# A change to a kernel

A Trainium2 kernel in raw Bass. Each change is traced through the code before it is run; then its result is given, and at the end why.

## The inputs

From the reference program:

~~~python
kernel_name = 'mk_macaron_d1_jaxref_r8_9c7f76'
~~~

The reference program's inputs, by name, type and shape:

~~~text
L0_attn_hidden_states: float32 [16, 256, 128]
L0_attn_attention_mask: int32 [4, 512]
L0_attn_Wk: float32 [128, 128]
L0_attn_bk: float32 [128]
L0_attn_Wka: float32 [128, 128]
L0_attn_bka: float32 [128]
L0_attn_Wv: float32 [128, 128]
L0_attn_bv: float32 [128]
L0_attn_gamma: float32 [128]
L0_attn_beta: float32 [128]
L0_ffn_w1_w: float32 [512, 128]
L0_ffn_w1_s: float32 [512]
L0_ffn_w2_w: float32 [512, 128]
L0_ffn_w2_s: float32 [512]
L0_ffn_h1_w: float32 [512, 512]
L0_ffn_h1_s: float32 [512]
L0_ffn_h2_w: float32 [512, 512]
L0_ffn_h2_s: float32 [512]
L0_ffn_w3_w: float32 [128, 512]
L0_ffn_w3_s: float32 [128]
~~~

## The kernel

This version passes the check below. Parts that the changes do not touch are left out, as marked.

~~~python
from contextlib import ExitStack
import concourse.bass as bass
from concourse import mybir
P = 128
F32 = mybir.dt.float32
F32R = mybir.dt.float32r
I32 = mybir.dt.int32
U16 = mybir.dt.uint16
ALU = mybir.AluOpType
ACT = mybir.ActivationFunctionType
AX_X = mybir.AxisListType.X
TOK = 512
SUB = TOK // P
ACT_Z = 2
EPS = 1e-5
WARM_UP = 10
VEC = {"s1": (0, 4), "s2": (4, 4), "sh1": (8, 4), "sh2": (12, 4), "s3": (16, 1),
       "gamma": (17, 1), "beta": (18, 1), "bk": (19, 1), "bka": (20, 1), "bv": (21, 1)}
NVEC = 22
START = {
    "PE": (
        "",
        "t p1.0 p1.1 p1.2 p1.3 flag:sum",
    ),
    "ACT": (
        "zwait z",
        "t bits:h1.3 tanh.0 bits:h2.0 tanh.1 high1.0 bits:h2.1 tanh.2 high1.1 bits:h2.3 tanh.3 high1.2 high1.3",
    ),
    "DVE": (
        "stats aggr veps bits:w1 norm",
        "bits:w2 vec:scales t bits:h1.0 bits:h1.1 bits:h1.2 gate.0 up.0 gate.1 up.1 bits:h2.2 gate.2 up.2 bits:w3 "
        "flag:raise flag:copy gate.3 up.3 low1.3 stats aggr veps",
    ),
}
FIRST_STEP = {
    "PE": "p2a.0 p2a.1 p2b.0 p2b.1 p2.2 p2.3 t p1.0 p1.1 p3.0 p1.2 p3.1 p1.3 p3.2 p3.3",
    "ACT": "gelu2.0 high2.0 gelu2.1 high2.1 1:zwait 1:z gelu2.2 high2.2 t gelu2.3 tanh.0 high2.3 tanh.1 high1.0 "
           "gelu3.0 high1.1 tanh.2 high3.0 gelu3.1 tanh.3 high1.2 high3.1 zwait z gelu3.2 high1.3 high3.2 gelu3.3 "
           "high3.3",
    "DVE": "low2.0 1:norm low2.1 low2.2 t stats low2.3 aggr veps gate.0 up.0 gate.1 up.1 low1.0 low1.1 gate.2 up.2 "
           "low3.0 gate.3 up.3 low1.2 norm low3.1 low1.3 low3.2 low3.3",
}
ORDER = {
    "PE": (
        "p2.0 p2.1 t p2.2 p1.0 p1.1 p2.3 a:t p1.2 p4 p1.3 a:keys p3.0 p3.1 dt a:logits p3.2 p3.3",
        "t p2.0 p2.1 p1.0 p1.1 p4 p2.2 a:values p2.3 b:t dt p1.2 p1.3 a:dt p3.0 b:keys p3.1 p3.2 p3.3 "
        "b:logits",
# ... lines 48 to 50 left out
    "ACT": (
        "gelu2.0 t high2.0 gelu2.1 high2.1 a:zwait gelu2.2 tanh.0 a:z high2.2 tanh.1 gelu2.3 a:t tanh.2 "
        "high1.0 zwait high2.3 high1.1 z tanh.3 high1.2 p4 a:keys gelu3.0 high1.3 high3.0 gelu3.1 a:logits "
        "high3.1 gelu3.2 gelu3.3 high3.2 high3.3",
        "t b:zwait gelu2.0 gelu2.1 b:z high2.0 tanh.0 high2.1 gelu2.2 p4 tanh.1 high2.2 gelu2.3 high1.0 b:t "
        "high1.1 high2.3 tanh.2 tanh.3 b:keys gelu3.0 high1.2 gelu3.1 high3.0 high3.1 high1.3 gelu3.2 "
        "high3.2 zwait gelu3.3 high3.3 b:logits z",
        "gelu2.0 p4 high2.0 gelu2.1 t high2.1 tanh.0 gelu2.2 high2.2 tanh.1 gelu2.3 high1.0 high2.3 high1.1 "
        "tanh.2 gelu3.0 high3.0 tanh.3 gelu3.1 high3.1 high1.2 gelu3.2 high3.2 high1.3 gelu3.3 zwait "
        "high3.3 z",
        "gelu2.0 t gelu2.1 high2.0 high2.1 tanh.0 gelu2.2 high2.2 gelu2.3 high2.3 tanh.1 tanh.2 high1.0 "
# ... lines 62 to 78 left out
POOL_FIRST = 3
AHEAD = {"stats": 2, "aggr": 2, "veps": 2, "norm": 2, "zwait": 2, "z": 2, "t": 1, "p1": 1, "tanh": 1, "gate": 1,
         "up": 1, "high1": 1, "low1": 1, "p4": -1, "dt": -1}
def macaron_block(nc, x, w1t, w2t, h1t, h2t, w3t, wkt, wkat, wvt, vecs, out, seq):
    D = wkt.shape[0]
    ntok = x.shape[1] // D * P
    HID = w1t.shape[1]
    MC = HID // P
    NT = ntok // TOK
    NB = ntok // P
    SCALE = float(D) ** -0.5
    assert D == P and TOK % seq == 0
    with ExitStack() as ctx:
        def sb(name, shape, dt=F32):
            return ctx.enter_context(nc.sbuf_tensor(name, shape, dt))
        def bank(name):
            return ctx.enter_context(nc.psum_tensor(name, [P, TOK], F32))
        def sem(name):
            return ctx.enter_context(nc.semaphore(name))
# ... lines 98 to 100 left out
        raw = {n: sb(f"raw_{n}", [P, k * m]) for n, (k, m) in names.items()}
        whi = {n: sb(f"hi_{n}", [P, k * m], F32R) for n, (k, m) in names.items()}
        wk = sb("wk", [P, D])
        wka = sb("wka", [P, D])
        wv = sb("wv", [P, D])
        ident = sb("ident", [P, P])
        seen = {(n, k): sb(f"seen_{n}_{k}", [P, HID]) for n, k in (("h1", 3), ("h2", 0), ("h2", 1), ("h2", 3))}
        z = sb("z", [P, TOK])
        xn_first = sb("xn_first", [P, TOK])
        xn_hi = sb("xn_hi", [P, TOK], F32R)
        xn_lo = sb("xn_lo", [P, TOK], F32R)
        tanh_b = [sb(f"tanh_{i}", [P, TOK]) for i in range(2)]
        gate_b = [sb(f"gate_{i}", [P, TOK]) for i in range(2)]
        full1 = [sb(f"full1_{i}", [P, TOK]) for i in range(2)]
        full23 = [sb(f"full23_{i}", [P, TOK]) for i in range(2)]
        act_hi = {n: sb(f"act{n}_hi", [P, MC, TOK], F32R) for n in (1, 2, 3)}
        act_lo = {n: sb(f"act{n}_lo", [P, MC, TOK], F32R) for n in (1, 2, 3)}
        delta = sb("delta", [P, TOK])
        adelta = sb("adelta", [P, TOK])
        h_t = sb("h_t", [P, TOK])
        keys = sb("keys", [P, TOK])
        kw = sb("kw", [P, TOK])
        csum = sb("csum", [P, TOK])
        rcsum = sb("rcsum", [P, TOK])
# ... lines 125 to 127 left out
        ones = sb("ones", [P, seq])
        vec = sb("vec", [P, NVEC])
        half = sb("half", [P, SUB])
        s1_half = sb("s1_half", [P, MC])
        s12_half = sb("s12_half", [P, MC])
        s3_half = sb("s3_half", [P, 1])
        bka_s = sb("bka_s", [P, 1])
        parts = [(n, k) for n in ("w1", "w2", "h1", "h2", "w3") for k in range(MC if n[0] == "h" else 1)]
        bits = sb("bits", [P, len(parts)])
        inexact = sb("inexact", [P, 1])
        flag_i = sb("flag_i", [P, 1], I32)
        stats = sb("stats", [P, SUB, 6])
        mv = sb("mv", [P, SUB, 2])
        veps = sb("veps", [P, SUB])
        fence = sb("fence", [P, 1])
        primed = sb("primed", [P, 1])
        neg_mean = sb("neg_mean", [P, SUB])
        rstd = sb("rstd", [P, SUB])
        nmr = sb("nmr", [P, SUB])
        gate_ps = [bank(f"gate_ps{i}") for i in range(2)]
        up_ps = [bank(f"up_ps{i}") for i in range(2)]
        hid_ps = [bank(f"hid_ps{i}") for i in range(2)]
        y_ps = bank("y_ps")
        xt_ps = bank("xt_ps")
        s_x0, s_x1t, s_xr, s_vec, s_w1, s_w2, s_w3, s_watt, s_out = (
            sem(n) for n in ("s_x0", "s_x1t", "s_xr", "s_vec", "s_w1", "s_w2", "s_w3", "s_watt", "s_out"))
        s_x0_half = sem("s_x0_half")
        s_h1 = [sem(f"s_h1_{k}") for k in range(MC)]
        s_h2 = [sem(f"s_h2_{k}") for k in range(MC)]
        s_const = sem("s_const")
        s_small = sem("s_small")
        s_whi = {n: sem(f"s_whi_{n}") for n in names}
        s_bits = sem("s_bits")
        s_inexact = sem("s_inexact")
        s_bn, s_mv, s_ve, s_pow, s_z, s_t = (sem(n) for n in ("s_bn", "s_mv", "s_ve", "s_pow", "s_z", "s_t"))
        s_nmr, s_za, s_t_half = sem("s_nmr"), sem("s_za"), sem("s_t_half")
        s_xhi, s_xlo = sem("s_xhi"), sem("s_xlo")
        s_fps = sem("s_fps")
        s_flag = sem("s_flag")
        s_gp, s_p1, s_tanh, s_gate, s_full1 = (sem(n) for n in ("s_gp", "s_p1", "s_tanh", "s_gate", "s_full1"))
        s_p = {n: sem(f"s_p{n}") for n in (2, 3)}
        s_gelu = {n: sem(f"s_gelu{n}") for n in (2, 3)}
        s_hi = {n: sem(f"s_hi{n}") for n in (1, 2, 3)}
        s_lo = {n: sem(f"s_lo{n}") for n in (1, 2, 3)}
        s_p4, s_delta, s_dt, s_x1 = (sem(n) for n in ("s_p4", "s_delta", "s_dt", "s_x1"))
        s_ht, s_key, s_keysb, s_att, s_kw, s_val = (
            sem(n) for n in ("s_ht", "s_key", "s_keysb", "s_att", "s_kw", "s_val"))
        s_cs, s_rc, s_wg, s_wgk, s_pool, s_adelta, s_at, s_x2 = (
            sem(n) for n in ("s_cs", "s_rc", "s_wg", "s_wgk", "s_pool", "s_adelta", "s_at", "s_x2"))
        def act_z(t):
            return 1 if isinstance(t, int) and t == 0 else ACT_Z
        def loaded(n, k):
            return {"w1": s_w1, "w2": s_w2, "w3": s_w3, "h1": s_h1[k], "h2": s_h2[k]}[n]
        def part(of, n, k):
            return of[n][:, k * HID:(k + 1) * HID]
        def col(name, m=0):
            return vec[:, VEC[name][0] + m:VEC[name][0] + m + 1]
        def wblk(parts, name, k, m):
            n = names[name][1]
            return parts[name][:, k * n + m * P:k * n + (m + 1) * P]
        def xblk(t, j):
            return x_sb[:, bass.ds(t * TOK + j * P, P)]
        def gate_home(T, m):
            return y_ps if isinstance(T, int) and (T, m) == (0, 2) else gate_ps[m % 2]
        def up_home(T, m):
            return hid_ps[1] if isinstance(T, int) and (T, m) == (0, 2) else up_ps[m % 2]
        def low_halves(n, k):
            return part(raw, n, k).bitcast(U16).rearrange("p (c two) -> p c two", two=2)[:, :, 0]
        block = ctx.enter_context(nc.Block())
        @block.sync
        def _(eng):
            def xload(t0, t1, s):
                eng.dma_start(x_sb[:, t0 * TOK:t1 * TOK], x[:, t0 * TOK:t1 * TOK]).then_inc(s, 16)
            eng.dma_start(x_sb[:, 0:TOK // 2], x[:, 0:TOK // 2]).then_inc(s_x0, 16)
            eng.dma_start(raw["w1"][:, :], w1t).then_inc(s_w1, 16)
            for k in (0, 2):
                eng.dma_start(part(raw, "h1", k), h1t[:, k * HID:(k + 1) * HID]).then_inc(s_h1[k], 16)
            xload(1, 2, s_x1t)
            for k in range(MC):
                eng.dma_start(part(raw, "h2", k), h2t[:, k * HID:(k + 1) * HID]).then_inc(s_h2[k], 16)
            eng.dma_start(raw["w3"][:, :], w3t).then_inc(s_w3, 16)
            eng.wait_ge(s_h2[MC - 1], 16)
            eng.wait_ge(s_w3, 16)
            xload(2, NT, s_xr)
            for dst, src in ((wk, wkt), (wka, wkat), (wv, wvt)):
                eng.dma_start(dst[:, :], src).then_inc(s_watt, 16)
            with eng.Fori(0, NT) as t:
                eng.wait_ge(s_x1, t + (NT + 1))
                eng.dma_start(out[:, bass.ds(t * TOK, TOK)],
                              x_sb[:, bass.ds(t * TOK + NT * TOK, TOK)]).then_inc(s_out, 16)
            eng.wait_ge(s_out, 16 * NT)
        @block.gpsimd
        def _(eng):
            for s in (s_adelta, s_x2, s_wgk, s_za):
                eng.sem_inc(s, 1)
            eng.memset(ident[:, :], 0.0).then_inc(s_const, 1)
            eng.memset(ones[:, :], 1.0).then_inc(s_const, 1)
            eng.memset(half[:, :], -0.5).then_inc(s_const, 1)
            eng.wait_ge(s_const, 3)
            eng.affine_select(out=ident[:, :], in_=ident[:, :], compare_op=ALU.not_equal, fill=1.0,
                              base=0, pattern=[[-1, P]], channel_multiplier=1).then_inc(s_const, 1)
            def norm(n):
                eng.wait_ge(s_ve, n + 1)
                eng.wait_ge(s_za, n + 1)
                eng.tensor_tensor(rstd[:, :], veps[:, :], half[:, :], ALU.pow).then_inc(s_pow, 1)
                eng.wait_ge(s_pow, n + 1)
                eng.tensor_tensor(nmr[:, :], neg_mean[:, :], rstd[:, :], ALU.mult).then_inc(s_nmr, 1)
            def hi(n, k):
                eng.wait_ge(loaded(n, k), 16)
                eng.tensor_copy(part(whi, n, k), part(raw, n, k)).then_inc(s_whi[n], 1)
            def low1(m):
                eng.wait_ge(s_hi[1], m + 1)
                eng.tensor_tensor(act_lo[1][:, m, :], full1[m % 2][:, :], act_hi[1][:, m, :].bitcast(F32),
                                  ALU.subtract).then_inc(s_lo[1], 1)
            norm(0)
            for k in range(MC):
                hi("h1", k)
            hi("w1", 0)
            hi("w2", 0)
            hi("h2", 0)
            for m in range(POOL_FIRST):
                low1(m)
                hi("h2", m + 1)
            norm(1)
            hi("w3", 0)
            with eng.Fori(2, 3 * NT) as n:
                norm(n)
        GROUP, ATT = 3, 2
        FIRST = 2
        LOOPS = NT // ATT
        assert FIRST + GROUP * LOOPS + 2 == 2 * NT
        def schedule(engine, emit, start):
            def step(i, order, L):
                for item in order.split():
                    which, _, stage = item.rpartition(":")
                    stage, _, chunk = stage.partition(".")
                    chunk = int(chunk) if chunk else None
                    if which in ("hi", "bits", "flag", "vec"):
                        emit(which, chunk, stage, L)
                    elif which.isdigit():
                        emit(stage, chunk, int(which), L)
                    elif which and L is not None:
                        emit("att_" + stage, chunk, ATT * L + "ab".index(which), L)
                    elif not which:
                        t = i + AHEAD.get(stage, 0)
                        if not isinstance(t, int) or 0 <= t < 2 * NT:
                            emit(stage, chunk, t, L)
            eng, orders = {"PE": nc.tensor, "ACT": nc.scalar, "DVE": nc.vector}[engine], ORDER[engine]
            if start:
                step(-2, START[engine][0], None)
                step(-1, START[engine][1], None)
                return
            step(0, FIRST_STEP[engine], None)
            for i in range(1, FIRST):
                step(i, orders[GROUP], None)
            with eng.Fori(0, LOOPS) as L:
                for s in range(GROUP):
                    step(GROUP * L + (FIRST + s), orders[s], L)
            for i in range(2 * NT - 2, 2 * NT + 1):
                step(i, orders[GROUP], None)
        class Uses:
            def __init__(self, start, per_loop):
                self.n, self.per_loop, self.loop_base = start, per_loop, None
            def peek(self, L):
                if L is not None and self.loop_base is None:
                    self.loop_base = self.n
                if L is None and self.loop_base is not None:
                    assert self.n == self.loop_base + self.per_loop
                    self.n, self.loop_base = self.n + (LOOPS - 1) * self.per_loop, None
                return self.n if L is None else L * self.per_loop + self.n
            def next(self, L):
                n = self.peek(L)
                self.n += 1
                return n
        @block.tensor
        def _(eng):
            def products(ps, blocks, done, general, first=True, last=True):
                seq_ = []
                for name, k, m, hi, lo in blocks:
                    for a, ready in (hi, lo):
                        if general:
                            seq_.append((wblk(raw, name, k, m), a.bitcast(F32), ready))
                        else:
                            seq_.append((wblk(whi, name, k, m), a, ready))
                for n, (w, a, ready) in enumerate(seq_):
                    if ready is not None:
                        eng.wait_ge(*ready)
                    mm = eng.matmul(ps, w, a, start=(first and n == 0), stop=(last and n == len(seq_) - 1))
                if done is not None:
                    mm.then_inc(done, 1)
            def layer(n, T, k, wait):
                c = MC * T + k + 1
                return ((act_hi[n][:, k, :], (s_hi[n], c) if wait else None),
                        (act_lo[n][:, k, :], (s_lo[n], c) if wait else None))
            def transpose4(dst, src, done, js=range(SUB)):
                for j in js:
                    mm = eng.transpose(dst[:, j * P:(j + 1) * P], src[:, j * P:(j + 1) * P], ident[:, :])
                mm.then_inc(done, 1)
            def p1(T, m, general):
                c = MC * T + m
                if isinstance(T, int) and T == 1 and m == 0:
                    eng.wait_ge(s_whi["w1"], 1)
                    eng.wait_ge(s_whi["w2"], 1)
                if isinstance(T, int) and (T, m) == (1, 0):
                    eng.wait_ge(s_full1, 1)
                else:
                    eng.wait_ge(s_full1, c - 1)
                hi, lo = (xn_hi[:, :], (s_xhi, T + 1)), (xn_lo[:, :], (s_xlo, T + 1))
                if m > 0:
                    hi, lo = (hi[0], None), (lo[0], None)
                products(gate_ps[m % 2][:, :], [("w1", 0, m, hi, lo)], s_gp, general)
                products(up_ps[m % 2][:, :], [("w2", 0, m, (hi[0], None), (lo[0], None))], s_p1, general)
            def p1_first(m):
                if m == 0:
                    eng.wait_ge(s_w1, 16)
                    eng.wait_ge(s_w2, 16)
                    eng.wait_ge(s_xhi, 1)
                    eng.wait_ge(s_xlo, 1)
                if m == 3:
                    eng.wait_ge(s_full1, 2)
                eng.matmul(gate_home(0, m)[:, :], wblk(raw, "w1", 0, m), xn_first[:, :], start=True,
                           stop=True).then_inc(s_gp, 1)
                eng.matmul(up_home(0, m)[:, :], wblk(raw, "w2", 0, m), xn_first[:, :], start=True,
                           stop=True).then_inc(s_p1, 1)
            def p23(n, T, m, general, ks=range(MC)):
                prev, w = (1, "h1") if n == 2 else (2, "h2")
                first, last = ks[0] == 0, ks[-1] == MC - 1
                if isinstance(T, int) and T == 0 and m == 0 and first:
                    eng.wait_ge(s_whi[w], MC)
                if isinstance(T, int) and (n, T, m) == (2, 0, 1) and first:
                    eng.wait_ge(s_full1, 3)
                if not first:
                    pass
                elif n == 2 and m < 2:
                    if not (isinstance(T, int) and T == 0):
                        eng.wait_ge(s_gelu[3], MC * T - MC + m + 3)
                elif n == 3 and m < 2:
                    eng.wait_ge(s_gelu[2], MC * T + m + 3)
                else:
                    eng.wait_ge(s_gelu[n], MC * T + m - 1)
                products(hid_ps[m % 2][:, :], [(w, k, m, *layer(prev, T, k, wait=(m == 0))) for k in ks],
                         s_p[n] if last else None, general, first, last)
            def flag_sum():
                eng.wait_ge(s_inexact, 1)
                eng.matmul(hid_ps[0][0:1, 0:1], inexact[:, 0:1], ones[:, 0:1], start=True, stop=True).then_inc(s_fps, 1)
            def stages(general, transposed, xt_reader):
                norms = Uses(transposed, GROUP + ATT)
                last = {"xt": xt_reader, "y": [(s_gate, 3)], "inside": False}
                def free(bank, reader):
                    for s, n in last[bank]:
                        eng.wait_ge(s, n)
                    last[bank] = [reader]
                def emit(stage, chunk, t, L):
                    if L is not None and not last["inside"]:
                        last.update(xt=[(s_xlo, GROUP * L + FIRST), (s_adelta, ATT * L + 1)],
                                    y=[(s_x1, GROUP * L + (FIRST - 1)), (s_x2, ATT * L + 1)], inside=True)
                    if L is None and last["inside"]:
                        last.update(xt=[(s_xlo, 2 * NT - 1), (s_adelta, NT + 1)],
                                    y=[(s_x1, 2 * NT - 3), (s_x2, NT + 1)], inside=False)
                    if stage == "flag":
                        flag_sum()
                    elif stage == "p1" and isinstance(t, int) and t == 0:
                        p1_first(chunk)
                    elif stage == "p1":
                        p1(t, chunk, general)
                    elif stage in ("p2a", "p2b"):
                        p23(2, t, chunk, general, range(0, 2) if stage == "p2a" else range(2, MC))
                    elif stage in ("p2", "p3"):
                        p23(int(stage[1]), t, chunk, general)
                    elif stage in ("t", "att_t"):
                        n = norms.next(L)
                        eng.wait_ge(s_z, n + 1)
                        eng.wait_ge(s_za, n + 2)
                        free("xt", (s_xlo if stage == "t" else s_ht, t + 1))
                        if isinstance(t, int) and t == 0:
                            transpose4(xt_ps, z, s_t, range(0, SUB // 2))
                            transpose4(y_ps, z, s_t_half, range(SUB // 2, SUB))
                        else:
                            transpose4(xt_ps, z, s_t)
                    elif stage == "p4":
                        if isinstance(t, int) and t == 0:
                            eng.wait_ge(s_whi["w3"], 1)
                        free("y", (s_delta, t + 1))
                        products(y_ps[:, :], [("w3", k, 0, *layer(3, t, k, wait=True)) for k in range(MC)],
                                 s_p4, general)
                    elif stage == "dt":
                        free("y", (s_x1, t + 1))
                        transpose4(y_ps, delta, s_dt)
                    elif stage == "att_keys":
                        free("xt", (s_keysb, t + 1))
                        eng.wait_ge(s_watt, 48)
                        eng.matmul(xt_ps[:, :], wk[:, :], h_t[:, :], start=True, stop=True).then_inc(s_key, 1)
                    elif stage == "att_logits":
                        free("xt", (s_kw, t + 1))
                        eng.matmul(xt_ps[:, :], wka[:, :], keys[:, :], start=True, stop=True).then_inc(s_att, 1)
                    elif stage == "att_values":
                        free("xt", (s_adelta, t + 2))
                        eng.matmul(xt_ps[:, :], wv[:, :], h_t[:, :], start=True, stop=True).then_inc(s_val, 1)
                    elif stage == "att_dt":
                        eng.wait_ge(s_adelta, t + 2)
                        free("y", (s_x2, t + 2))
                        transpose4(y_ps, adelta, s_at)
                return emit
            eng.wait_ge(s_const, 4)
            for _ in range(WARM_UP):
                eng.matmul(y_ps[0:1, 0:seq], ones[:, 0:1], ones[:, :], start=True, stop=True)
            schedule("PE", stages(False, 0, []), True)
            with eng.register("flag") as flag:
                eng.wait_ge(s_flag, 1)
                eng.reg_load(flag, flag_i[0:1, 0:1])
                with eng.If_eq(flag, 0):
                    schedule("PE", stages(False, 1, [(s_xhi, 1), (s_xlo, 1)]), False)
                with eng.Else():
                    schedule("PE", stages(True, 1, [(s_xhi, 1), (s_xlo, 1)]), False)
        @block.scalar
        def _(eng):
            eng.dma_start(x_sb[:, TOK // 2:TOK], x[:, TOK // 2:TOK]).then_inc(s_x0_half, 16)
            eng.dma_start(raw["w2"][:, :], w2t).then_inc(s_w2, 16)
            eng.dma_start(vec[:, :], vecs).then_inc(s_vec, 16)
            for k in (1, 3):
                eng.dma_start(part(raw, "h1", k), h1t[:, k * HID:(k + 1) * HID]).then_inc(s_h1[k], 16)
            eng.wait_ge(s_const, 3)
            eng.activation(primed[:, :], half[:, 0:1], ACT.Gelu)
            def hi(n, k):
                eng.wait_ge(loaded(n, k), 16)
                eng.activation(part(whi, n, k), part(raw, n, k), ACT.Copy).then_inc(s_whi[n], 1)
            def tanh(T, m):
                c = MC * T + m
                if isinstance(T, int) and c == 0:
                    eng.wait_ge(s_small, 4)
                eng.wait_ge(s_gp, c + 1)
                if not (isinstance(T, int) and c < 2):
                    eng.wait_ge(s_gate, c - 1)
                eng.activation(tanh_b[m % 2][:, :], gate_home(T, m)[:, :], ACT.Tanh,
                               scale=s1_half[:, m:m + 1]).then_inc(s_tanh, 1)
            def high1(T, m):
                eng.wait_ge(s_full1, MC * T + m + 1)
                eng.activation(act_hi[1][:, m, :], full1[m % 2][:, :], ACT.Copy).then_inc(s_hi[1], 1)
            def gelu(n, T, m):
                eng.wait_ge(s_p[n], MC * T + m + 1)
                if n == 2 and m < 2:
                    if not (isinstance(T, int) and T == 0):
                        eng.wait_ge(s_lo[3], MC * T - MC + m + 3)
                elif n == 3 and m < 2:
                    eng.wait_ge(s_lo[2], MC * T + m + 3)
                else:
                    eng.wait_ge(s_lo[n], MC * T + m - 1)
                eng.activation(full23[m % 2][:, :], hid_ps[m % 2][:, :], ACT.Gelu,
                               scale=col("sh1" if n == 2 else "sh2", m)).then_inc(s_gelu[n], 1)
            def high23(n, T, m):
                eng.wait_ge(s_gelu[n], MC * T + m + 1)
                eng.activation(act_hi[n][:, m, :], full23[m % 2][:, :], ACT.Copy).then_inc(s_hi[n], 1)
            def or_bits(n, k):
                eng.wait_ge(loaded(n, k), 16)
                q = parts.index((n, k))
                eng.activation(seen[n, k][:, :], low_halves(n, k), ACT.Copy, accum_out=bits[:, q:q + 1]).then_inc(s_bits, 1)
            def z_blocks(t):
                for j in range(act_z(t)):
                    zz = eng.activation(z[:, j * P:(j + 1) * P], xblk(t, j), ACT.Identity, bias=nmr[:, j:j + 1],
                                        scale=rstd[:, j:j + 1])
                zz.then_inc(s_za, 1)
            norms, z_norms = Uses(0, GROUP + ATT), Uses(0, GROUP + ATT)
            def emit(stage, chunk, t, L):
                if stage == "hi":
                    hi(t, chunk or 0)
                elif stage == "bits":
                    or_bits(t, chunk or 0)
                elif stage == "tanh":
                    tanh(t, chunk)
                elif stage == "high1":
                    high1(t, chunk)
                elif stage in ("zwait", "att_zwait"):
                    n = z_norms.next(L)
                    eng.wait_ge(s_nmr, n + 1)
                    if not isinstance(n, int) or n > 0:
                        eng.wait_ge(s_t, n)
                elif stage in ("z", "att_z"):
                    z_blocks(t)
                elif stage in ("gelu2", "gelu3"):
                    gelu(int(stage[-1]), t, chunk)
                elif stage in ("high2", "high3"):
                    high23(int(stage[-1]), t, chunk)
                elif stage == "p4":
                    eng.wait_ge(s_p4, t + 1)
                    eng.activation(delta[:, :], y_ps[:, :], ACT.Copy, scale=s3_half[:, 0:1]).then_inc(s_delta, 1)
                elif stage == "t":
                    eng.wait_ge(s_t, norms.next(L) + 1)
                    if isinstance(t, int) and t == 0:
                        eng.activation(xn_first[:, 0:TOK // 2], xt_ps[:, 0:TOK // 2], ACT.Copy).then_inc(s_xhi, 1)
                    else:
                        eng.activation(xn_hi[:, :], xt_ps[:, :], ACT.Copy).then_inc(s_xhi, 1)
                elif stage == "att_t":
                    eng.wait_ge(s_t, norms.next(L) + 1)
                    eng.activation(h_t[:, :], xt_ps[:, :], ACT.Identity, bias=col("beta"),
                                   scale=col("gamma")).then_inc(s_ht, 1)
                elif stage == "att_keys":
                    eng.wait_ge(s_key, t + 1)
                    eng.wait_ge(s_wgk, t + 1)
                    eng.activation(keys[:, :], xt_ps[:, :], ACT.Identity, bias=col("bk")).then_inc(s_keysb, 1)
                elif stage == "att_logits":
                    eng.wait_ge(s_att, t + 1)
                    eng.activation(kw[:, :], xt_ps[:, :], ACT.Exp, bias=bka_s[:, 0:1],
                                   scale=SCALE).then_inc(s_kw, 1)
            schedule("ACT", emit, True)
            schedule("ACT", emit, False)
        @block.vector
        def _(eng):
            def scales():
                eng.wait_ge(s_vec, 16)
                eng.tensor_scalar(s1_half[:, :], vec[:, 0:MC], 0.5, None, ALU.mult).then_inc(s_small, 1)
                eng.tensor_scalar(s3_half[:, :], col("s3"), 0.5, None, ALU.mult).then_inc(s_small, 1)
                eng.tensor_scalar(bka_s[:, :], col("bka"), SCALE, None, ALU.mult).then_inc(s_small, 1)
                eng.wait_ge(s_small, 3)
                eng.tensor_tensor(s12_half[:, :], s1_half[:, :], vec[:, 4:4 + MC], ALU.mult).then_inc(s_small, 1)
            def or_bits(n, k):
                eng.wait_ge(loaded(n, k), 16)
                q = parts.index((n, k))
                eng.tensor_reduce(bits[:, q:q + 1], low_halves(n, k), AX_X, ALU.max).then_inc(s_bits, 1)
            def raise_flag():
                eng.wait_ge(s_bits, len(parts))
                eng.tensor_reduce(inexact[:, :], bits[:, :], AX_X, ALU.max).then_inc(s_inexact, 1)
            def copy_flag():
                eng.wait_ge(s_fps, 1)
                eng.tensor_copy(flag_i[0:1, :], hid_ps[0][0:1, 0:1]).then_inc(s_flag, 1)
            def norm_stats(t):
                for j in range(SUB):
                    if isinstance(t, int) and (t, j) == (0, SUB // 2):
                        eng.wait_ge(s_x0_half, 16)
                    eng.bn_stats(stats[:, j, :], xblk(t, j)).then_inc(s_bn, 1)
            def norm_aggr(n):
                eng.wait_ge(s_bn, SUB * n + SUB)
                eng.memset(fence[:, :], 0.0)
                for j in range(SUB):
                    eng.bn_aggr(mv[:, j, :], stats[:, j, :]).then_inc(s_mv, 1)
            def norm_veps(n, a, b):
                eng.wait_ge(s_mv, SUB * n + SUB)
                eng.tensor_scalar(neg_mean[:, :], mv[:, :, 0], -1.0, None, ALU.mult)
                eng.tensor_scalar(veps[:, :], mv[:, :, 1], a, b, ALU.mult, ALU.add).then_inc(s_ve, 1)
            def norm_apply(n, t):
                if isinstance(n, int) and n == 0:
                    eng.wait_ge(s_pow, 1)
                else:
                    eng.wait_ge(s_nmr, n + 1)
                    eng.wait_ge(s_t, n)
                for j in range(act_z(t), SUB):
                    zz = eng.tensor_scalar(z[:, j * P:(j + 1) * P], xblk(t, j), mv[:, j, 0:1], rstd[:, j:j + 1],
                                           ALU.subtract, ALU.mult)
                zz.then_inc(s_z, 1)
            def gate(T, m):
                c = MC * T + m
                eng.wait_ge(s_tanh, c + 1)
                if not (isinstance(T, int) and c < 2):
                    eng.wait_ge(s_full1, c - 1)
                eng.scalar_tensor_tensor(gate_b[m % 2][:, :], tanh_b[m % 2][:, :], 1.0, gate_home(T, m)[:, :],
                                         ALU.add, ALU.mult).then_inc(s_gate, 1)
            def up(T, m):
                c = MC * T + m
                eng.wait_ge(s_gate, c + 1)
                eng.wait_ge(s_p1, c + 1)
                if not (isinstance(T, int) and c < 2):
                    eng.wait_ge(s_lo[1], c - 1)
                eng.scalar_tensor_tensor(full1[m % 2][:, :], up_home(T, m)[:, :], s12_half[:, m:m + 1],
                                         gate_b[m % 2][:, :], ALU.mult, ALU.mult).then_inc(s_full1, 1)
            def low(n, T, m):
                eng.wait_ge(s_hi[n], MC * T + m + 1)
                if n == 1 and isinstance(T, int) and T == 0:
                    eng.wait_ge(s_lo[1], POOL_FIRST)
                full = full1 if n == 1 else full23
                eng.tensor_tensor(act_lo[n][:, m, :], full[m % 2][:, :], act_hi[n][:, m, :].bitcast(F32),
                                  ALU.subtract).then_inc(s_lo[n], 1)
            def batches():
                return [slice(b * seq, (b + 1) * seq) for b in range(TOK // seq)]
            norms = {stage: Uses(0, GROUP + ATT) for stage in ("aggr", "veps", "norm")}
            x2_adds = Uses(0, ATT)
            def emit(stage, chunk, t, L):
                if stage == "bits":
                    or_bits(t, chunk or 0)
                elif stage == "flag":
                    (raise_flag if t == "raise" else copy_flag)()
                elif stage == "vec":
                    scales()
                elif stage == "stats":
                    if L is None and t == 0:
                        eng.wait_ge(s_x0, 16)
                    elif L is None and t == 1:
# ... lines 613 to 626 left out
                    norm_veps(norms["veps"].next(L), 1.0, EPS)
                elif stage == "att_veps":
                    norm_veps(norms["veps"].next(L), 1.0 + EPS, EPS * EPS)
# ... lines 630 to 674 left out
                                             ALU.add, ALU.mult).then_inc(s_adelta, 1)
                elif stage == "att_dt":
                    x2_adds.next(L)
                    eng.wait_ge(s_at, t + 1)
                    eng.tensor_tensor(x_sb[:, bass.ds(t * TOK + NT * TOK, TOK)], x_sb[:, bass.ds(t * TOK, TOK)],
                                      y_ps[:, :], ALU.add).then_inc(s_x2, 1)
            schedule("DVE", emit, True)
            schedule("DVE", emit, False)
def kernel(**inputs):
    import numpy as _np
    import concourse.bacc as _bacc
    from concourse import mybir as _mybir
    from concourse.bass_utils import run_bass_kernel_spmd as _run
    def get(n):
        return _np.asarray(inputs[n])
    X = get("L0_attn_hidden_states")
    nb, seq, D = X.shape
    def blocks(a):
        return _np.ascontiguousarray(a.reshape(-1, P, a.shape[1]).transpose(1, 0, 2).reshape(P, -1))
    arrays = {"x": blocks(X.reshape(nb * seq, D))}
    for n, src in (("w1t", "L0_ffn_w1_w"), ("w2t", "L0_ffn_w2_w"), ("h1t", "L0_ffn_h1_w"), ("h2t", "L0_ffn_h2_w"),
                   ("w3t", "L0_ffn_w3_w"), ("wkt", "L0_attn_Wk"), ("wkat", "L0_attn_Wka"), ("wvt", "L0_attn_Wv")):
        arrays[n] = blocks(get(src).T)
    cols = [get(f"L0_ffn_{n}_s").reshape(-1, P).T for n in ("w1", "w2", "h1", "h2", "w3")]
    cols += [get(f"L0_attn_{n}").reshape(1, P).T for n in ("gamma", "beta", "bk", "bka", "bv")]
    arrays["vecs"] = _np.ascontiguousarray(_np.concatenate(cols, axis=1))
    nc = _bacc.Bacc("TRN2", target_bir_lowering=False, num_devices=1)
    args = [nc.dram_tensor(n, a.shape, _mybir.dt.from_np(a.dtype), kind="ExternalInput").ap()
            for n, a in arrays.items()]
    out = nc.dram_tensor("out", arrays["x"].shape, F32, kind="ExternalOutput").ap()
    macaron_block(nc, *args, out, seq)
    r = _run(nc, [arrays], core_ids=[0])
    return r.results[0]["out"].reshape(P, -1, D).transpose(1, 0, 2).reshape(nb, seq, D)
~~~

## The check

Each version is built for the chip and then run in the instruction-level simulator with its race detector on. The run must end, and the outputs must be finite and agree with the reference within bounds. A version can fail by a data race, a semaphore race, a deadlock, NaN or inf, wrong values, a read of memory that it has not written, or a refusal by the build. The simulator fills memory that was never written with NaN and refuses most reads of bytes that still belong to an earlier tile. The race detector takes semaphore waits and drains, with what follows from them, as order. Queue order serves between TensorE's matmuls and transposes, except in the row-tile case below; on another engine it does not order a compute instruction's write after an earlier compute instruction's read, whatever the distance. It also counts as data races, when nothing orders them, two engines on one PSUM bank and 32-partition quadrant, reads included; two matmuls from different row tiles of one tiling mode into one bank and quadrant; and two Pool instructions in which different Q7 cores both read or both write the same 16 partitions, the cores being counted from each operand's start partition. A wait on an engine's compute instruction covers its earlier compute instructions. Most reads of SBUF or PSUM bytes last written under another tensor's name are refused, padding included.

## Change 1, to the kernel above

~~~diff
--- before.py
+++ after.py
@@ -13,32 +13,32 @@
 SUB = TOK // P
 ACT_Z = 2
 EPS = 1e-5
-WARM_UP = 10
+WARM_UP = 7
 VEC = {"s1": (0, 4), "s2": (4, 4), "sh1": (8, 4), "sh2": (12, 4), "s3": (16, 1),
        "gamma": (17, 1), "beta": (18, 1), "bk": (19, 1), "bka": (20, 1), "bv": (21, 1)}
 NVEC = 22
 START = {
     "PE": (
         "",
-        "t p1.0 p1.1 p1.2 p1.3 flag:sum",
+        "t p1.0 p1.1 flag:sum1 p1.2 p1.3",
     ),
     "ACT": (
         "zwait z",
-        "t bits:h1.3 tanh.0 bits:h2.0 tanh.1 high1.0 bits:h2.1 tanh.2 high1.1 bits:h2.3 tanh.3 high1.2 high1.3",
+        "t bits:h1.3 bits:h1.2 tanh.0 bits:h2.0 tanh.1 zwait z high1.0 tanh.2 high1.1 tanh.3 high1.2 1:t high1.3",
     ),
     "DVE": (
         "stats aggr veps bits:w1 norm",
-        "bits:w2 vec:scales t bits:h1.0 bits:h1.1 bits:h1.2 gate.0 up.0 gate.1 up.1 bits:h2.2 gate.2 up.2 bits:w3 "
-        "flag:raise flag:copy gate.3 up.3 low1.3 stats aggr veps",
+        "bits:w2 vec:scales t bits:h1.0 bits:h1.1 stats aggr veps flag:raise1 gate.0 up.0 flag:copy1 gate.1 up.1 "
+        "norm gate.2 up.2 gate.3 up.3 1:t low1.3",
     ),
 }
+SECOND_LAYER = "p2a.0 t p2a.1 p2b.0 p2b.1 p2c.0 p2c.1 p1.0 p2d.0 p2d.1 p2.2 p1.1 flag:sum2 p2.3"
 FIRST_STEP = {
-    "PE": "p2a.0 p2a.1 p2b.0 p2b.1 p2.2 p2.3 t p1.0 p1.1 p3.0 p1.2 p3.1 p1.3 p3.2 p3.3",
-    "ACT": "gelu2.0 high2.0 gelu2.1 high2.1 1:zwait 1:z gelu2.2 high2.2 t gelu2.3 tanh.0 high2.3 tanh.1 high1.0 "
-           "gelu3.0 high1.1 tanh.2 high3.0 gelu3.1 tanh.3 high1.2 high3.1 zwait z gelu3.2 high1.3 high3.2 gelu3.3 "
-           "high3.3",
-    "DVE": "low2.0 1:norm low2.1 low2.2 t stats low2.3 aggr veps gate.0 up.0 gate.1 up.1 low1.0 low1.1 gate.2 up.2 "
-           "low3.0 gate.3 up.3 low1.2 norm low3.1 low1.3 low3.2 low3.3",
+    "PE": "p1.2 p3.0 p3.1 p1.3 p3.2 p3.3",
+    "ACT": "bits:h2.1 tanh.0 gelu2.0 high2.0 gelu2.1 high2.1 high1.0 gelu2.2 tanh.1 high2.2 high1.1 gelu2.3 high2.3 "
+           "tanh.2 gelu3.0 high1.2 high3.0 tanh.3 gelu3.1 high3.1 high1.3 zwait z gelu3.2 high3.2 gelu3.3 high3.3",
+    "DVE": "bits:h2.2 gate.0 up.0 low2.0 bits:h2.3 low2.1 low1.0 bits:w3 flag:raise2 low2.2 flag:copy2 gate.1 up.1 "
+           "low1.1 low2.3 stats gate.2 up.2 aggr veps low3.0 low1.2 gate.3 up.3 low3.1 norm low1.3 low3.2 low3.3",
 }
 ORDER = {
     "PE": (
@@ -104,7 +104,7 @@
         wka = sb("wka", [P, D])
         wv = sb("wv", [P, D])
         ident = sb("ident", [P, P])
-        seen = {(n, k): sb(f"seen_{n}_{k}", [P, HID]) for n, k in (("h1", 3), ("h2", 0), ("h2", 1), ("h2", 3))}
+        seen = {(n, k): sb(f"seen_{n}_{k}", [P, HID]) for n, k in (("h1", 2), ("h1", 3), ("h2", 0), ("h2", 1))}
         z = sb("z", [P, TOK])
         xn_first = sb("xn_first", [P, TOK])
         xn_hi = sb("xn_hi", [P, TOK], F32R)
@@ -134,8 +134,8 @@
         bka_s = sb("bka_s", [P, 1])
         parts = [(n, k) for n in ("w1", "w2", "h1", "h2", "w3") for k in range(MC if n[0] == "h" else 1)]
         bits = sb("bits", [P, len(parts)])
-        inexact = sb("inexact", [P, 1])
-        flag_i = sb("flag_i", [P, 1], I32)
+        inexact = sb("inexact", [P, 2])
+        flag_i = sb("flag_i", [P, 2], I32)
         stats = sb("stats", [P, SUB, 6])
         mv = sb("mv", [P, SUB, 2])
         veps = sb("veps", [P, SUB])
@@ -157,7 +157,7 @@
         s_const = sem("s_const")
         s_small = sem("s_small")
         s_whi = {n: sem(f"s_whi_{n}") for n in names}
-        s_bits = sem("s_bits")
+        s_bits = {n: sem(f"s_bits_{n}") for n in names}
         s_inexact = sem("s_inexact")
         s_bn, s_mv, s_ve, s_pow, s_z, s_t = (sem(n) for n in ("s_bn", "s_mv", "s_ve", "s_pow", "s_z", "s_t"))
         s_nmr, s_za, s_t_half = sem("s_nmr"), sem("s_za"), sem("s_t_half")
@@ -200,9 +200,9 @@
                 eng.dma_start(x_sb[:, t0 * TOK:t1 * TOK], x[:, t0 * TOK:t1 * TOK]).then_inc(s, 16)
             eng.dma_start(x_sb[:, 0:TOK // 2], x[:, 0:TOK // 2]).then_inc(s_x0, 16)
             eng.dma_start(raw["w1"][:, :], w1t).then_inc(s_w1, 16)
-            for k in (0, 2):
-                eng.dma_start(part(raw, "h1", k), h1t[:, k * HID:(k + 1) * HID]).then_inc(s_h1[k], 16)
+            eng.dma_start(part(raw, "h1", 0), h1t[:, 0:HID]).then_inc(s_h1[0], 16)
             xload(1, 2, s_x1t)
+            eng.dma_start(part(raw, "h1", 2), h1t[:, 2 * HID:3 * HID]).then_inc(s_h1[2], 16)
             for k in range(MC):
                 eng.dma_start(part(raw, "h2", k), h2t[:, k * HID:(k + 1) * HID]).then_inc(s_h2[k], 16)
             eng.dma_start(raw["w3"][:, :], w3t).then_inc(s_w3, 16)
@@ -240,15 +240,17 @@
                 eng.tensor_tensor(act_lo[1][:, m, :], full1[m % 2][:, :], act_hi[1][:, m, :].bitcast(F32),
                                   ALU.subtract).then_inc(s_lo[1], 1)
             norm(0)
+            eng.wait_ge(s_z, 1)
             for k in range(MC):
                 hi("h1", k)
             hi("w1", 0)
             hi("w2", 0)
+            norm(1)
             hi("h2", 0)
             for m in range(POOL_FIRST):
                 low1(m)
-                hi("h2", m + 1)
-            norm(1)
+            for k in range(1, MC):
+                hi("h2", k)
             hi("w3", 0)
             with eng.Fori(2, 3 * NT) as n:
                 norm(n)
@@ -256,7 +258,7 @@
         FIRST = 2
         LOOPS = NT // ATT
         assert FIRST + GROUP * LOOPS + 2 == 2 * NT
-        def schedule(engine, emit, start):
+        def schedule(engine, emit, part):
             def step(i, order, L):
                 for item in order.split():
                     which, _, stage = item.rpartition(":")
@@ -273,9 +275,12 @@
                         if not isinstance(t, int) or 0 <= t < 2 * NT:
                             emit(stage, chunk, t, L)
             eng, orders = {"PE": nc.tensor, "ACT": nc.scalar, "DVE": nc.vector}[engine], ORDER[engine]
-            if start:
+            if part == "start":
                 step(-2, START[engine][0], None)
                 step(-1, START[engine][1], None)
+                return
+            if part == "second":
+                step(0, SECOND_LAYER, None)
                 return
             step(0, FIRST_STEP[engine], None)
             for i in range(1, FIRST):
@@ -367,12 +372,16 @@
                     eng.wait_ge(s_gelu[n], MC * T + m - 1)
                 products(hid_ps[m % 2][:, :], [(w, k, m, *layer(prev, T, k, wait=(m == 0))) for k in ks],
                          s_p[n] if last else None, general, first, last)
-            def flag_sum():
-                eng.wait_ge(s_inexact, 1)
-                eng.matmul(hid_ps[0][0:1, 0:1], inexact[:, 0:1], ones[:, 0:1], start=True, stop=True).then_inc(s_fps, 1)
+            def flag_sum(layers):
+                eng.wait_ge(s_inexact, layers)
+                if layers == 2:
+                    eng.wait_ge(s_gate, 3)
+                home = hid_ps[0] if layers == 1 else y_ps
+                eng.matmul(home[0:1, 0:1], inexact[:, layers - 1:layers], ones[:, 0:1], start=True,
+                           stop=True).then_inc(s_fps, 1)
             def stages(general, transposed, xt_reader):
                 norms = Uses(transposed, GROUP + ATT)
-                last = {"xt": xt_reader, "y": [(s_gate, 3)], "inside": False}
+                last = {"xt": xt_reader, "y": [(s_flag, 2)], "inside": False}
                 def free(bank, reader):
                     for s, n in last[bank]:
                         eng.wait_ge(s, n)
@@ -385,13 +394,13 @@
                         last.update(xt=[(s_xlo, 2 * NT - 1), (s_adelta, NT + 1)],
                                     y=[(s_x1, 2 * NT - 3), (s_x2, NT + 1)], inside=False)
                     if stage == "flag":
-                        flag_sum()
+                        flag_sum(int(t[-1]))
                     elif stage == "p1" and isinstance(t, int) and t == 0:
                         p1_first(chunk)
                     elif stage == "p1":
                         p1(t, chunk, general)
-                    elif stage in ("p2a", "p2b"):
-                        p23(2, t, chunk, general, range(0, 2) if stage == "p2a" else range(2, MC))
+                    elif stage in ("p2a", "p2b", "p2c", "p2d"):
+                        p23(2, t, chunk, general, ["abcd".index(stage[-1])])
                     elif stage in ("p2", "p3"):
                         p23(int(stage[1]), t, chunk, general)
                     elif stage in ("t", "att_t"):
@@ -431,14 +440,20 @@
             eng.wait_ge(s_const, 4)
             for _ in range(WARM_UP):
                 eng.matmul(y_ps[0:1, 0:seq], ones[:, 0:1], ones[:, :], start=True, stop=True)
-            schedule("PE", stages(False, 0, []), True)
+            schedule("PE", stages(False, 0, []), "start")
             with eng.register("flag") as flag:
                 eng.wait_ge(s_flag, 1)
                 eng.reg_load(flag, flag_i[0:1, 0:1])
                 with eng.If_eq(flag, 0):
-                    schedule("PE", stages(False, 1, [(s_xhi, 1), (s_xlo, 1)]), False)
+                    schedule("PE", stages(False, 1, [(s_xhi, 1), (s_xlo, 1)]), "second")
                 with eng.Else():
-                    schedule("PE", stages(True, 1, [(s_xhi, 1), (s_xlo, 1)]), False)
+                    schedule("PE", stages(True, 1, [(s_xhi, 1), (s_xlo, 1)]), "second")
+                eng.wait_ge(s_flag, 2)
+                eng.reg_load(flag, flag_i[0:1, 1:2])
+                with eng.If_eq(flag, 0):
+                    schedule("PE", stages(False, 2, [(s_xlo, 2)]), "rest")
+                with eng.Else():
+                    schedule("PE", stages(True, 2, [(s_xlo, 2)]), "rest")
         @block.scalar
         def _(eng):
             eng.dma_start(x_sb[:, TOK // 2:TOK], x[:, TOK // 2:TOK]).then_inc(s_x0_half, 16)
@@ -480,7 +495,7 @@
             def or_bits(n, k):
                 eng.wait_ge(loaded(n, k), 16)
                 q = parts.index((n, k))
-                eng.activation(seen[n, k][:, :], low_halves(n, k), ACT.Copy, accum_out=bits[:, q:q + 1]).then_inc(s_bits, 1)
+                eng.activation(seen[n, k][:, :], low_halves(n, k), ACT.Copy, accum_out=bits[:, q:q + 1]).then_inc(s_bits[n], 1)
             def z_blocks(t):
                 for j in range(act_z(t)):
                     zz = eng.activation(z[:, j * P:(j + 1) * P], xblk(t, j), ACT.Identity, bias=nmr[:, j:j + 1],
@@ -528,8 +543,8 @@
                     eng.wait_ge(s_att, t + 1)
                     eng.activation(kw[:, :], xt_ps[:, :], ACT.Exp, bias=bka_s[:, 0:1],
                                    scale=SCALE).then_inc(s_kw, 1)
-            schedule("ACT", emit, True)
-            schedule("ACT", emit, False)
+            schedule("ACT", emit, "start")
+            schedule("ACT", emit, "rest")
         @block.vector
         def _(eng):
             def scales():
@@ -542,13 +557,18 @@
             def or_bits(n, k):
                 eng.wait_ge(loaded(n, k), 16)
                 q = parts.index((n, k))
-                eng.tensor_reduce(bits[:, q:q + 1], low_halves(n, k), AX_X, ALU.max).then_inc(s_bits, 1)
-            def raise_flag():
-                eng.wait_ge(s_bits, len(parts))
-                eng.tensor_reduce(inexact[:, :], bits[:, :], AX_X, ALU.max).then_inc(s_inexact, 1)
-            def copy_flag():
-                eng.wait_ge(s_fps, 1)
-                eng.tensor_copy(flag_i[0:1, :], hid_ps[0][0:1, 0:1]).then_inc(s_flag, 1)
+                eng.tensor_reduce(bits[:, q:q + 1], low_halves(n, k), AX_X, ALU.max).then_inc(s_bits[n], 1)
+            def raise_flag(layers):
+                known = ("w1", "w2", "h1") if layers == 1 else ("h2", "w3")
+                for n in known:
+                    eng.wait_ge(s_bits[n], sum(q == n for q, _ in parts))
+                upto = sum(q in ("w1", "w2", "h1") for q, _ in parts) if layers == 1 else len(parts)
+                eng.tensor_reduce(inexact[:, layers - 1:layers], bits[:, 0:upto], AX_X,
+                                  ALU.max).then_inc(s_inexact, 1)
+            def copy_flag(layers):
+                eng.wait_ge(s_fps, layers)
+                home = hid_ps[0] if layers == 1 else y_ps
+                eng.tensor_copy(flag_i[0:1, layers - 1:layers], home[0:1, 0:1]).then_inc(s_flag, 1)
             def norm_stats(t):
                 for j in range(SUB):
                     if isinstance(t, int) and (t, j) == (0, SUB // 2):
@@ -603,7 +623,7 @@
                 if stage == "bits":
                     or_bits(t, chunk or 0)
                 elif stage == "flag":
-                    (raise_flag if t == "raise" else copy_flag)()
+                    (raise_flag if t[:-1] == "raise" else copy_flag)(int(t[-1]))
                 elif stage == "vec":
                     scales()
                 elif stage == "stats":
@@ -678,8 +698,8 @@
                     eng.wait_ge(s_at, t + 1)
                     eng.tensor_tensor(x_sb[:, bass.ds(t * TOK + NT * TOK, TOK)], x_sb[:, bass.ds(t * TOK, TOK)],
                                       y_ps[:, :], ALU.add).then_inc(s_x2, 1)
-            schedule("DVE", emit, True)
-            schedule("DVE", emit, False)
+            schedule("DVE", emit, "start")
+            schedule("DVE", emit, "rest")
 def kernel(**inputs):
     import numpy as _np
     import concourse.bacc as _bacc
~~~

### Trace

1. The diff in order.
 - `WARM_UP` 10 to 7: fewer warm-up matmuls into `y_ps`.
 - `START`, new `SECOND_LAYER`, `FIRST_STEP`: all three engines reordered. Tile 1's norm, z and `1:t` move into START, and the flag splits into sum1/sum2, raise1/raise2 and copy1/copy2.
 - `seen` keys: h1.2 replaces h2.3. `inexact` and `flag_i` become [P, 2]. `s_bits` becomes one semaphore per weight.
 - Sync DMA: the h1.2 load moves behind x tile 1.
 - Pool: `wait_ge(s_z, 1)` added, `norm(1)` moved before `hi("h2", 0)`, remaining h2 conversions after the `low1` calls.
 - `schedule` takes "start", "second" or "rest".
 - `flag_sum(layers)` uses `hid_ps[0]` or `y_ps`. First y reader is now `(s_flag, 2)`.
 - p2a to p2d are one k each. PE has two If/Else pairs.
 - `or_bits`, `raise_flag`, `copy_flag` follow the new names.

2. Flag data. `parts` has 11 columns: w1, w2, h1 x4, h2 x4, w3. raise1 waits s_bits w1=1, w2=1, h1=4. DVE gives h1.0 and h1.1, ACT gives h1.3 and h1.2, so 4 arrive. It reads columns 0:6, and ACT's h2.0 writes column 6, which is disjoint. raise2 waits h2=4 (ACT h2.0, h2.1; DVE h2.2, h2.3) and w3=1, then reads 0:11, so the second flag still covers w1, w2 and h1. ACT's four `seen` keys match its four bits items. Closed.

3. Flag banks. sum1 writes `hid_ps[0]`; copy1 reads it. p2a.0 writes that bank only after `eng.wait_ge(s_flag, 1)`. sum2 writes `y_ps`, last read by tanh.2 and gate.2 of tile 0. `eng.wait_ge(s_gate, 3)` covers gate.2, which itself waits s_tanh 3. The first p4 frees y through `(s_flag, 2)`, after copy2's read. Closed.

4. Does moving tile 1's statistics ahead clobber tile 0's? `norm_veps` for n=1 writes `neg_mean`, which Pool's nmr(0) reads. DVE's `t` precedes it; that stage's body is partly left out, but PE's transposes it consumes wait `s_za` at 2, which follows ACT's wait on `s_nmr` 1. norm(1) on Pool waits s_ve 2 and s_za 2, so rstd and nmr are free. z(1) on ACT writes blocks 0 and 1 after s_t 1, whose transposes read exactly those blocks. DVE's blocks 2 and 3 rest on the left-out DVE `t` wait, which stays ahead of norm.

5. START for a deadlock. ACT's zwait needs Pool norm(1), which needs DVE veps(1), placed before gate.0; Pool's items between norm(0) and norm(1) need only loads and s_z 1. up.2 needs s_lo[1] 1 from Pool low1(0), after high1.0. ACT's `1:t` needs s_t 2 from PE's t in SECOND_LAYER; PE reaches it with s_flag 1, s_hi[1] 1, s_lo[1] 1, s_z 2 and s_za 3, all earlier. p2c.0 needs s_lo[1] 3, and high1.2 stands before `1:t`. p2d.0 needs s_lo[1] 4 from DVE low1.3 after `1:t`, and PE's t stands well before. No cycle.

6. Interleaved p2 groups: p2x.0 writes `hid_ps[0]`, p2x.1 `hid_ps[1]`; start only at k=0 and stop at k=3. The intervening p1.0 writes `gate_ps[0]` and `up_ps[0]`, and t writes `xt_ps`. By the Trainium skill's PSUM page, clearing of the written-bits stays inside one bank, so no group is cut. p2a.1 waits s_full1 3 for up.2's read of `hid_ps[1]`. Closed.

7. Does p1.0 now precede reads that it used to follow? Before, PE ran `p2a.0 p2a.1 p2b.0 p2b.1 p2.2 p2.3 t p1.0`; tile 1's p1.0 finished after all of tile 0's p2. Now it is `... p2c.1 p1.0 p2d.0 p2d.1 p2.2 p1.1 flag:sum2 p2.3`. `act_hi[1]` is one [P, MC, TOK] tensor, indexed by m alone, so tile 1 overwrites tile 0's chunks.

8. The writer: ACT `high1(1, 0)` waits `s_full1, MC * T + m + 1`, that is 5, and writes `act_hi[1][:, 0, :]`. s_full1 reaches 5 with DVE up.0 of tile 1, which needs s_p1 5, raised by p1.0. p2.2 and p2.3 are behind p1.0 on PE, so this wait no longer covers them.

9. Does ACT's own order cover them? New ACT FIRST_STEP: `bits:h2.1 tanh.0 gelu2.0 high2.0 gelu2.1 high2.1 high1.0 gelu2.2 ...`. The strongest preceding wait is gelu2.1's s_p[2] 2, raised by p2d.1. p2.2 raises 3, and its wait comes with gelu2.2, after high1.0. The printed later orders put high1.0 after gelu2.3, which waits s_p[2] at MC * T + 4; that closed it there.

10. The reader: p2.2 for tile 0 waits `s_gelu[2]` at 1, then multiplies `act_hi[1][:, k, :]` for k=0 to 3. gelu2.0 precedes high1.0 on ACT, so p2.2 may start before high1.0, but nothing orders its k=0 read before or after the write. DVE side: up.0 has waited nothing of p2.2 either. A write on ACT and a read on PE of the same bytes therefore stand unordered. By the same path DVE `low1.0` writes `act_lo[1][:, 0, :]` after s_hi[1] 5, again with nothing from p2.2: its preceding low2.1 only needs s_hi[2] 2.

11. p2.3: it follows sum2, which waits s_inexact 2 from raise2. raise2 follows low1.0 on DVE, which waits s_hi[1] 5, raised by high1.0. So p2.3 always reads tile 1's chunk 0 in place of tile 0's: wrong numbers for hidden block 3 of tile 0. high1.1 (s_full1 6, after gelu2.2) also has no order with p2.3's k=1 read, since only the later gelu2.3 waits for p2.3.

12. Does the run reach this point? tanh.0 needs s_gp 5 from p1.0, which waits s_full1 1, s_xhi 2, s_xlo 2. p2.2 needs gelu2.0. low2.2 needs p2.2, which precedes sum2. copy2 needs sum2, whose raise2 needs bits:h2.1, first on ACT. p1.1 needs s_full1 4. No cycle.

13. Remaining counts: ACT's t happens for tiles 0 and 1 before FIRST_STEP, PE `Uses` starts at 1 and then 2, and `[(s_xlo, 2)]` matches tile 1's reader. These agree.

14. Weighing: the missing order between p2.2's reads and high1.0/low1.0 exists on every schedule and is met while running, before outputs are compared. p2.3's stale-tile read is certain too, but shows only in the final comparison. The forecast is a data race on `act_hi[1]` chunk 0, with wrong values behind it.

Verdict before the run: it fails with a data race (chance of passing: 3 in 100).

### Result

The version failed with a data race.

~~~text
RaceCondition: Single-core race (core 0)
WRITE(act1_hi) without proper synchronization with prior op READ(act1_hi) which is PE instruction #45, but this WRITE is only synchronized with PE instructions through #44.
Prior Instruction I-235 :  PE Matmult wait:S[s_gelu2]>=1 out=[dt.float32@hid_ps0_set:[[512, 128], [1, 512]]] in=[dt.float32r@act1_hi_set:[[2048, 128], [1, 512]], dt.float32r@hi_h1_set+256:[[2048, 128], [1, 128]]] start_tensor_calc=True stop_tensor_calc=False tile_size=(128, 128) tile_position=(0, 0) 
Current Instruction I-2443 : ACT Activation wait:S[s_full1]>=5 out=[dt.float32r@act1_hi_set:[[2048, 128], [1, 512]]] in=[dt.float32@full1_0_set:[[512, 128], [1, 512]], 0, 1, 0] func=ActivationFunctionType.Copy  update:S[s_hi1]++1
~~~

## Trying a fix

Steps 8 to 11 found this fault. PE #45, I-235, is p2.2's first matmul, reading chunk 0 after s_gelu2 1; #44 ends p2d.1; I-2443 is high1.0 at s_full1 5. High1.0 and high1.1 must follow gelu2.3; low1.0 must then leave its place before raise2.

~~~diff
--- before.py
+++ after.py
@@ -36,7 +36,7 @@
 FIRST_STEP = {
     "PE": "p1.2 p3.0 p3.1 p1.3 p3.2 p3.3",
-    "ACT": "bits:h2.1 tanh.0 gelu2.0 high2.0 gelu2.1 high2.1 high1.0 gelu2.2 tanh.1 high2.2 high1.1 gelu2.3 high2.3 "
+    "ACT": "bits:h2.1 tanh.0 gelu2.0 high2.0 gelu2.1 high2.1 gelu2.2 tanh.1 high2.2 gelu2.3 high2.3 high1.0 high1.1 "
            "tanh.2 gelu3.0 high1.2 high3.0 tanh.3 gelu3.1 high3.1 high1.3 zwait z gelu3.2 high3.2 gelu3.3 high3.3",
-    "DVE": "bits:h2.2 gate.0 up.0 low2.0 bits:h2.3 low2.1 low1.0 bits:w3 flag:raise2 low2.2 flag:copy2 gate.1 up.1 "
+    "DVE": "bits:h2.2 gate.0 up.0 low2.0 bits:h2.3 low2.1 bits:w3 flag:raise2 low2.2 flag:copy2 gate.1 up.1 low1.0 "
            "low1.1 low2.3 stats gate.2 up.2 aggr veps low3.0 low1.2 gate.3 up.3 low3.1 norm low1.3 low3.2 low3.3",
 }
~~~

gelu2.3 waits s_p[2] 4, so both ACT writes follow p2.3; low1.0 and low1.1 inherit that through s_hi[1] 5 and 6. The new risk is a cycle: raise2, sum2, p2.3, gelu2.3, high1.0, low1.0 now runs forward, and low2.2 needs only p2.2 and p1.1 from PE. up.2 still finds s_lo[1] 5. Counts are unchanged; a hidden fault in left-out lines remains possible. Chance of passing: 86 in 100.

The patched version passed the check.

The run confirms that the reorder clears the race and brings no deadlock; the patched version was not run on a chip. It cures the fault: `high1.0` and `high1.1` follow `gelu2.3`'s wait for `p2.3`, and `low1.0` and `low1.1` follow them. It gives up tile 1's early split, its overlap with `p2.2` and `p2.3`, but keeps the early `p1.0`. The changes to the ACT order and to the DVE order ran only together.

## Why change 1 failed

The rule comes from the check and the message: a wait on PE covers its instructions only up to the one that raised the count. The original kernel had `gelu2.3` before `high1.0` on ACT, and that wait covers all of tile 0's `p2`; `low1.0` inherited it through `s_hi[1]`. It also had tile 1's `p1.0` behind `p2.3` on PE, so the wait for `s_full1` 5 covered the same reads. The change took away both: it put `p1.0` before `p2.2` on PE and `high1.0` before `gelu2.2` on ACT.

A chip would be harmed by the failing version (not run): `p2.3` follows `raise2`, itself behind `low1.0`, so it would read tile 1's chunk 0 for tile 0.

The trace in hindsight. The forecast of a data race was right. Steps 7 to 10 decided it, with step 9 naming the missing `s_p[2]` wait. Recounted: `s_full1` 5 is 4*1+0+1, and `p2.2` waits `s_gelu[2]` at 4*0+2-1 = 1. Step 4 rested partly on the left-out DVE `t` body and said so. The wrong-values fault of step 11 is absent from the patched version, where `raise2` no longer waits behind `low1.0` and `p2.3` comes before `high1.0`. The report stops at the hi-half read; the race of `low1.0` with `act_lo[1]` and that of `high1.1` with `p2.3` were not reported, and the same reorder removes both.

To carry over. When a reorder moves the next tile's first layer ahead of this tile's last second-layer matmuls, list each writer of the shared activation buffer and check that some wait before it covers the last matmul reading the old tile's values in the bytes that it overwrites.
